# A change to a kernel

A Trainium2 kernel in raw Bass. Each change is traced through the code before it is run; then its result is given, and at the end why.

## The inputs

From the reference program:

~~~python
kernel_name = 'mk_recurrent_d1_jaxref_r4_34a3f0'
~~~

The reference program's inputs, by name, type and shape:

~~~text
L0_attn_x: float32 [4, 2048, 256]
L0_attn_Wq: float32 [256, 256]
L0_attn_bq: float32 [256]
L0_attn_Wk: float32 [256, 256]
L0_attn_bk: float32 [256]
L0_attn_Wv: float32 [256, 256]
L0_attn_bv: float32 [256]
L0_attn_gamma: float32 [1]
L0_ffn_w_gate: float32 [704, 256]
L0_ffn_w_up: float32 [704, 256]
L0_ffn_w_down: float32 [256, 704]
~~~

## The kernel

This version passes the check below. Parts that the changes do not touch are left out, as marked.

~~~python
from contextlib import ExitStack
import concourse.bass as bass
from concourse import mybir
from concourse.alu_op_type import AluOpType as ALU
ACT = mybir.ActivationFunctionType
AX = mybir.AxisListType
F32 = mybir.dt.float32
F16 = mybir.dt.float16
BF16 = mybir.dt.bfloat16
P = 128
D = 256
I = 704
BATCHES = 4
TOKENS = 2048
ROWS = BATCHES * TOKENS
PAIRS = ROWS // (2 * P)
PB = TOKENS // (2 * P)
# ... lines 18 to 20 left out
CH = I // 2
CB = CH // BLK
KD = D // P
# ... lines 24 to 27 left out
RING = 12
TRING = 14
GRING = 10
ENDS = PB - 1
LEADA, LEADB, LEADN, LEADT, LAGH, LAGE = 3, 2, 2, 1, 2, PB + 3
# ... lines 33 to 41 left out
def build(nc, x, Wq, bq, Wk, bk, Wv, bv, gamma, w_gate, w_up, w_down, out):
    xf = x.rearrange("b c d -> (b c) d").rearrange("(u p j) d -> u p (j d)", p=P, j=2)
    of = out.rearrange("b c d -> (b c) d").rearrange("(u p j) d -> u p (j d)", p=P, j=2)
    with ExitStack() as ctx:
# ... lines 46 to 51 left out
        GU = ps("GU", [P, 2, 2, 512])
        TR = ps("TR", [P, 2, 1024], F16)
        DS = ps("DS", [P, 512])
# ... lines 55 to 59 left out
        lift = sb("lift", [P, P], F16)
# ... lines 61 to 83 left out
        gring = sb("gring", [P, GRING, 2, D])
# ... lines 85 to 124 left out
        t1q, t1k, prod = HLs, As, wqkv
# ... lines 126 to 129 left out
        raw = sb("raw", [P, KD, D])
# ... lines 131 to 139 left out
        unm = sb("unm", [P, 1])
        Mx = sb("Mx", [P, 2, KD, D], F16)
        Rx = sb("Rx", [P, D], F16)
# ... lines 143 to 149 left out
        wraw = gring[:, :, :, :].rearrange("p a b c -> p (a b c)")[:, 0:GUR * D]
        draw = h[:, 0, :]
        spare = gring[:, :, :, :].rearrange("p a b c -> p (a b c)")[:, GUR * D:2 * GRING * D]
        w_t, w_T, w_g = ((a, b_, a) for a, b_ in ((ht, h[:, 1, :]), (hT, spare),
# ... lines 154 to 159 left out
        names = """consts ones table w_in0 w_in1 w_in2 small_w x_in0 x_in1 stats aggr var_m var_e rstd nb_d xs_done xhi
            xlo xamax xss_d xrr_d xs1_d xs2_d xt_d xT_d xw_d xg_d xhiq xloq x_tr x_ev gu_d sil_d h_d ham_d
            hss_d hrr_d hmx_d hbe_d hbq_d hs1_d hs2_d hun_d ht_d hT_d hw_d hg_d hhiq hloq hA_tr hB_tr hA_ev
            hB_ev down_d g_d s_d y_d o_d xe_in0 xe_in1 xend_in out_d0 out_d1 wamax wmaxd wmax_tr wtopd walld wbet wkapd wssd wrrd
            ws1d ws2d wtd wTd wwd wgd whid wlod dupd w_tr w_ev wd_ev a_tr a_ev wvs_mm wvs_ev bpre gram_d
            gram_e1 gram_e2 sum_rd sum_ev lh_tr G_ev t1_mm t1_ev prod1 prod_d col_mm norm_mm tcol_d
            nrm1 nrm2 row_ev inv_d n_tr n_ev raw_mm raw_ev cs_mm cs_ev pm_mm den1 den2 den3 den4 gt_d gi_d rt_d
            tmp_d mt_d mtop_d top_mm kap1 kap_d unm_d m_tr r_tr mhi_d rhi_d mats""".split()
        S = {n: sem(n) for n in names}
        def wait(eng, name, value):
            if not (isinstance(value, int) and value <= 0):
                eng.wait_ge(S[name], value)
        def ring(t, u, n):
            if isinstance(u, int):
                return t[:, u % n]
            k = t[:, bass.ds(u % n, 1)]
            dims = "b c" if len(t.shape) == 4 else "b c d"
            return k.rearrange(f"p a {dims} -> p (a b) {dims[2:]}")
        def rows(t, u):
            if isinstance(u, int):
                return t[u]
            return t[bass.ds(u.with_bounds(min_val=0, max_val=PAIRS - 1), 1)].rearrange("o p n -> p (o n)")
# ... lines 182 to 188 left out
            return ap.rearrange("p (n e) -> p n e", e=2)
        def spread(ap, blks):
# ... lines 191 to 207 stand in the diff
        def own_value(eng, value, low, high):
            r = eng.alloc_register()
            eng.reg_add(r, value, 0)
            return eng.snap(r, min_val=low, max_val=high)
        def batch_step(p):
            b = max(0, min(BATCHES - 1, (p - 4) // PB))
            return b, p - (b + 1) * PB + 3
        def drive(eng, iteration):
            for p in range(-LEADT, PB + 4):
                iteration(p, p % 2, *batch_step(p))
            with eng.Fori(1, BATCHES - 1) as b:
                for i in range(4, PB + 4):
                    later, step = batch_step(i)
                    iteration(b * PB + i, i % 2, b + later, step)
            for p in range((BATCHES - 1) * PB + 4, PAIRS + 1):
                iteration(p, p % 2, *batch_step(p))
            for p in range(PAIRS + 1, PAIRS + LAGE + 1):
                iteration(p, p % 2, *batch_step(p), tail=True, h_at=p if p == PAIRS + 1 else None)
        def active(p, tail, h_at):
            if tail:
                on = dict.fromkeys(("xf", "xa", "xb", "xn", "xt", "m", "mb"), False)
                return on | dict(h=h_at is not None, e=p - LAGE < PAIRS, o=True)
            if isinstance(p, int):
                has = lambda u: 0 <= u < PAIRS
                return dict(xf=has(p + LEADA + 1), xa=has(p + LEADA), xb=has(p + LEADB), xn=has(p + LEADN), xt=has(p + LEADT), m=has(p), mb=has(p - 1),
                            h=has(p - LAGH), e=has(p - LAGE), o=has(p - LAGE - 1))
            return dict.fromkeys(("xf", "xa", "xb", "xn", "xt", "m", "mb", "h", "e", "o"), True)
        def at_end(p):
# ... lines 236 to 246 stand in the diff
                out_.append((wraw[:, r0 * D:r1 * D], [paired(gun[q][:, r0 * D:r1 * D]) for q in range(2)], (r1 - r0) * XB))
            off = [0, 64]
# ... lines 249 to 252 left out
        def gate_up_copies(r):
            wview = wgu[:, :, :, :, :].rearrange("p q k m n -> p (q k) m n")
            tv = GU[:, r % 2, 0, :].rearrange("p (c n) -> p c n", c=4)
# ... lines 256 to 261 left out
        def down_slots(p, j):
            n = 2 * p + j if isinstance(p, int) else -1
            return list(enumerate(down_groups()))[2 * n:2 * n + 2] if 0 <= n < len(down_groups()) // 2 else []
# ... lines 265 to 275 left out
        def _(sp):
# ... lines 277 to 299 left out
            def iteration(p, k, b=0, i=-1, tail=False, h_at=None):
# ... lines 301 to 303 left out
                if isinstance(p, int) and p == PAIRS - 1:
                    for name, value in (("xs_done", PAIRS), ("xlo", PAIRS), ("xt_d", PAIRS), ("xg_d", PAIRS)):
                        sp.wait_ge(S[name], value)
                    for z in range(ENDS):
                        sp.dma_start(xend[z], rows(xf, PAIRS - ENDS + z)).then_inc(S["xend_in"], 16)
                if on["e"] and not (isinstance(p, int) and p - LAGE >= PAIRS - ENDS):
                    ke = (k + LAGE) % 2
                    sp.dma_start(xe[:, ke], rows(xf, p - LAGE)).then_inc(S[f"xe_in{ke}"], 16)
                if on["o"]:
                    e = p - LAGE - 1
                    wait(sp, "o_d", e + 1)
# ... lines 315 to 317 left out
            sp.wait_ge(S["out_d0"], 8 * PAIRS + 16)
            sp.wait_ge(S["out_d1"], 8 * PAIRS + 16)
        @block.gpsimd
        def _(pool):
# ... lines 322 to 331 left out
            def w_divide(z):
                src, _, blks = w_units()[z]
# ... lines 334 to 346 left out
            def x_low(p, k):
                u, q = p + LEADA, (k + LEADA) % 2
                wait(pool, "xhi", u + 1)
                slot = ring(xnat, u, RING)
                g.tensor_tensor(slot[:, :, D:2 * D], xs[:, q], slot[:, :, 0:D], ALU.subtract).then_inc(S["xlo"], 1)
            def x_divide(p, k):
                u, q = p + LEADA, (k + LEADA) % 2
                wait(pool, "xrr_d", u + 1)
                wait(pool, "xg_d", u - 1)
                g.tensor_tensor(paired_in_order(xt[:, q]), in_order(xs[:, q].rearrange("p j d -> p (j d)")),
                                spread_in_order(xrr[:, :], 2 * XB), ALU.mult).then_inc(S["xt_d"], 1)
            x_rstd(-3)
            w_divide(0)
            x_low(-3, 1)
            w_divide(1)
            x_divide(-3, 1)
            x_rstd(-2)
            w_divide(2)
            x_low(-2, 0)
            x_divide(-2, 0)
            x_rstd(-1)
            def norm_products(b):
                for z, (t1, wT) in enumerate(((t1q, wqT), (t1k, wkT))):
                    wait(pool, "t1_ev", 2 * b + 2)
# ... lines 371 to 373 left out
            def iteration(p, k, b=0, i=-1, tail=False, h_at=None):
                on = active(p, tail, h_at)
                if i == 3:
                    wait(pool, "gram_d", 2 * b + 2)
                if on["mb"]:
                    u, q = p - 1, (k + 1) % 2
                    wait(pool, "hrr_d", u + 1)
                    wait(pool, "hg_d", u)
# ... lines 382 to 393 stand in the diff
                    else:
# ... lines 395 to 404 stand in the diff
            drive(pool, iteration)
        @block.scalar
        def _(act):
            a = nc.scalar
            def w_abs(z):
                _, _, blks = w_units()[z]
# ... lines 411 to 419 left out
            def attention_weights_out():
                for i, dst in enumerate((wqT, wkT)):
# ... lines 422 to 425 left out
            def silu(p, j, c):
                n = 4 * p + 2 * j + c
                wait(act, "gu_d", n + 1)
                wait(act, "h_d", n - 1)
                if isinstance(n, int) and n == 0:
                    act.wait_ge(S["wkapd"], 1)
                a.activation(sil[:, c], GU[:, c, 0, 0:CH], ACT.Silu, scale=wkap[:, 0:1]).then_inc(S["sil_d"], 1)
            def hidden_out(p, j):
                n = 2 * (p - LAGH) + j
# ... lines 435 to 439 left out
            def xn_out(u, at, j, done):
                rows_ = ring(xnT, u, TRING)[:, j].rearrange("p (z m) t -> p z m t", m=KD)
# ... lines 442 to 445 left out
            def rows_out(p, k, j, n_on, e_on, b, i):
# ... lines 447 to 450 left out
                if not n_on:
# ... lines 452 to 458 stand in the diff
            def g_out(p, k, j, e_on):
                u = p - LAGH
# ... lines 461 to 467 stand in the diff
                u, q = p + LEADB, (k + LEADB) % 2
# ... lines 469 to 481 left out
            def x_high(p, k):
                u, q = p + LEADA, (k + LEADA) % 2
                wait(act, "xss_d", u + 1)
                wait(act, "xhiq", u - 1)
                a.copy(xs1[:, q], xss[:, q]).then_inc(S["xs1_d"], 1)
            def h_high(p, k):
# ... lines 488 to 491 left out
                wait(act, "g_d", 2 * (u - 1))
# ... lines 493 to 495 left out
                for j in range(2):
                    own = slice(j * HB, (j + 1) * HB)
                    a.activation(hs1[:, q, own], hss[:, own], ACT.Copy, scale=hbq[:, j:j + 1]).then_inc(S["hs1_d"], 1)
            def x_norm(p, k):
# ... lines 500 to 506 left out
                if isinstance(p, int) and p == 0:
# ... lines 508 to 511 left out
                a.copy(ring(xnat, u, RING)[:, :, 0:D], xs[:, q]).then_inc(S["xhi"], 1)
# ... lines 513 to 517 left out
            x_high(-3, 1)
# ... lines 519 to 524 left out
            for r in range(0, GUR, 2):
                gate_up_out(r)
                if r == 2:
                    x_high(-2, 0)
# ... lines 529 to 535 left out
            def iteration(p, k, b=0, i=-1, tail=False, h_at=None):
                on = active(p, tail, h_at)
                h_p = p if h_at is None else h_at
                if i == 3:
                    wait(act, "gram_d", 2 * b + 2)
                if on["xa"]:
# ... lines 542 to 545 left out
                if on["h"]:
                    hidden_out(h_p, 0)
                if on["xb"]:
                    x_abs(p, k)
                if on["m"]:
# ... lines 551 to 558 stand in the diff
                    h_abs(p)
                if on["xt"]:
                    rows_out(p, k, 0, on["xn"], on["e"], b, i)
                if on["h"]:
                    g_out(h_p, k, 0, on["e"])
                if on["m"]:
                    silu(p, 1, 0)
# ... lines 566 to 571 stand in the diff
                    rows_out(p, k, 1, on["xn"], on["e"], b, i)
                if on["h"]:
                    g_out(h_p, k, 1, on["e"])
# ... lines 575 to 579 left out
        def _(dve):
            v = nc.vector
            v.memset(ones32[:, :], 1.0).then_inc(S["ones"], 1)
            v.memset(lift[:, :], 0.0).then_inc(S["bpre"], 1)
            v.memset(Rx[:, :], 0.0).then_inc(S["bpre"], 1)
# ... lines 585 to 590 left out
            v.memset(lift[0:1, :], XSCALE).then_inc(S["bpre"], 1)
            v.memset(lift[32:33, :], XSCALE).then_inc(S["bpre"], 1)
# ... lines 593 to 600 left out
            def x_scales(p, k, part):
                u, q = p + LEADA, (k + LEADA) % 2
                if part == 0:
                    wait(dve, "xs_done", u + 1)
                    v.tensor_reduce(xam[:, :], xs[:, q].rearrange("p j (b k) -> p (j b) k", b=XB), AX.X, ALU.max, apply_absolute_value=True).then_inc(S["xamax"], 1)
                if part == 1:
                    wait(dve, "xamax", u + 1)
                    v.tensor_scalar(xss[:, q], xam[:, :], TIE / 6.0, 1e-12 * XSCALE, ALU.mult, ALU.max).then_inc(S["xss_d"], 1)
                if part == 2:
                    wait(dve, "xss_d", u + 1)
                    wait(dve, "xt_d", u)
                    v.reciprocal(xrr[:, :], xss[:, q]).then_inc(S["xrr_d"], 1)
                if part == 3:
                    wait(dve, "xs1_d", u + 1)
                    v.scalar_tensor_tensor(xs2[:, q], xss[:, q], 1.0, xs1[:, q], ALU.mult, ALU.subtract).then_inc(S["xs2_d"], 1)
            def x_round(p, k, part):
                u, q = p + LEADB, (k + LEADB) % 2
                if part == 0:
                    wait(dve, "xT_d", u + 1)
                    v.scalar_tensor_tensor(xt[:, q], xT[:, :], CUT, xt[:, q], ALU.max, ALU.subtract).then_inc(S["xw_d"], 1)
                if part == 1:
                    wait(dve, "xw_d", u + 1)
                    v.scalar_tensor_tensor(xg[:, :], xT[:, :], CUT, xt[:, q], ALU.max, ALU.subtract).then_inc(S["xg_d"], 1)
                if part == 2:
                    wait(dve, "xg_d", u + 1)
                    wait(dve, "xs2_d", u + 1)
                    wait(dve, "x_tr", 2 * (u - 1))
# ... lines 628 to 636 stand in the diff
                                       sil[:, c], ALU.mult, ALU.mult).then_inc(S["h_d"], 1)
            def h_scales(p, k, part):
                u, q = p, k
                if part == 0:
                    wait(dve, "h_d", 4 * u + 4)
                    v.tensor_reduce(per_block(ham[:, :]), paired_in_order(h[:, q]), AX.X, ALU.max,
                                    apply_absolute_value=True).then_inc(S["ham_d"], 1)
                if part == 1:
                    wait(dve, "ham_d", u + 1)
                    v.tensor_scalar(hss[:, :], ham[:, :], TIE / 6.0, 1e-12, ALU.mult, ALU.max).then_inc(S["hss_d"], 1)
                if part == 2:
                    wait(dve, "hss_d", u + 1)
                    v.reciprocal(hrr[:, q], hss[:, :]).then_inc(S["hrr_d"], 1)
            def h_parts(p, k, part):
                u, q = p - 1, (k + 1) % 2
                if part == 0:
                    wait(dve, "hun_d", u)
                    v.tensor_reduce(hmx[:, :], hss[:, :].rearrange("p (j b) -> p j b", j=2), AX.X, ALU.max).then_inc(S["hmx_d"], 1)
                if part == 1:
# ... lines 656 to 658 left out
                if part == 2:
                    wait(dve, "hs1_d", 2 * u + 2)
                    for j in range(2):
                        own = slice(j * HB, (j + 1) * HB)
                        v.scalar_tensor_tensor(hs2[:, q, own], hss[:, own], hbq[:, j:j + 1], hs1[:, q, own],
                                               ALU.mult, ALU.subtract).then_inc(S["hs2_d"], 1)
            def h_round(p, k, part):
                u, q = p - 1, (k + 1) % 2
                if part == 0:
                    wait(dve, "hT_d", u + 1)
                    v.scalar_tensor_tensor(ht[:, 0:2 * I], hT[:, 0:2 * I], CUT, ht[:, 0:2 * I], ALU.max, ALU.subtract).then_inc(S["hw_d"], 1)
                if part == 1:
                    wait(dve, "hw_d", u + 1)
                    v.scalar_tensor_tensor(hg[:, 0:2 * I], hT[:, 0:2 * I], CUT, ht[:, 0:2 * I], ALU.max, ALU.subtract).then_inc(S["hg_d"], 1)
                if part >= 2:
                    j = part - 2
                    wait(dve, "hg_d", u + 1)
                    wait(dve, "hs2_d", 2 * u + 2)
                    wait(dve, "hB_tr", 2 * (u - 1))
# ... lines 678 to 692 stand in the diff
                    m = int(step == "gram1")
                    wait(dve, "gram_d", 2 * b + m + 1)
# ... lines 695 to 698 left out
                    v.scalar_tensor_tensor(As[:, m, m * P:D], G[:, m * P:D], down, HLs[:, m, m * P:D],
                                           ALU.mult, ALU.add).then_inc(S["gram_e2"], 1)
                if step == "sums":
                    wait(dve, "x_ev", 2 * ((b + 1) * PB - 1))
# ... lines 703 to 705 left out
                if step == "turn":
                    wait(dve, "lh_tr", b + 1)
                    v.tensor_tensor(Gs[:, :, :], G[:, :].rearrange("p (k n) -> p k n", k=KD), As[:, :, :], ALU.add).then_inc(S["G_ev"], 1)
                if step in ("t1q", "t1k"):
                    i, t1 = (0, t1q) if step == "t1q" else (1, t1k)
# ... lines 711 to 715 left out
                    last.then_inc(S["t1_ev"], 1)
                if step == "cols":
                    wait(dve, "col_mm", b + 1)
                    v.tensor_tensor(tcol[:, :], G[:, 0:4], bcolc[:, :], ALU.add).then_inc(S["tcol_d"], 1)
                    v.tensor_tensor(tqrow[:, :], G[0:1, D:2 * D], cbq[:, :], ALU.add).then_inc(S["row_ev"], 1)
                    wait(dve, "tcol_d", b + 1)
                    v.tensor_tensor(nrm[:, :], tcol[:, :], bcol[:, :], ALU.mult).then_inc(S["nrm1"], 1)
                if step == "norms":
                    wait(dve, "norm_mm", b + 1)
                    wait(dve, "nrm1", b + 1)
                    v.tensor_tensor(nrm[:, :], G[:, 0:4], nrm[:, :], ALU.add).then_inc(S["nrm2"], 1)
                if step == "raw":
                    wait(dve, "inv_d", b + 1)
                    wait(dve, "raw_mm", b + 1)
                    for m in range(KD):
                        last = v.tensor_scalar(raw[:, m], G[:, m * D:(m + 1) * D], inv[:, 2 + m:3 + m], None, ALU.mult)
# ... lines 732 to 775 left out
                if step in ("high_low", "high_low_row"):
                    v.tensor_scalar(unm[:, :], ktop[:, :], 1.0 / (MTOP * XSCALE), None, ALU.mult).then_inc(S["unm_d"], 1)
# ... lines 778 to 780 left out
                    v.tensor_scalar(Mx[:, 0], gm, kap[:, 0:1], None, ALU.mult).then_inc(S["mhi_d"], 1)
                    wait(dve, "mhi_d", b + 1)
                    v.scalar_tensor_tensor(Mx[:, 1], gm, kap[:, 0:1], Mx[:, 0], ALU.mult, ALU.subtract).then_inc(S["mats"], 1)
                if step in ("row", "high_low_row"):
                    wait(dve, "r_tr", b + 1)
                    v.tensor_scalar(Rx[0:1, :], G[0:1, 0:D], kap[0:1, 0:1], None, ALU.mult).then_inc(S["rhi_d"], 1)
                    wait(dve, "rhi_d", b + 1)
                    v.scalar_tensor_tensor(Rx[32:33, :], G[0:1, 0:D], kap[0:1, 0:1], Rx[0:1, :], ALU.mult,
                                           ALU.subtract).then_inc(S["mats"], 1)
            def w_scales(z):
                src, _, blks = w_units()[z]
# ... lines 792 to 802 left out
            def w_parts():
                dve.wait_ge(S["wmax_tr"], 1)
                v.tensor_reduce(wtop[:, :], DS[0:2, 0:P], AX.X, ALU.max).then_inc(S["wtopd"], 1)
# ... lines 806 to 808 left out
                v.tensor_scalar(wbeta[:, :], DS[:, 0:2], 6e-12, 1.0 / WTOP, ALU.max, ALU.mult).then_inc(S["wbet"], 1)
# ... lines 810 to 822 left out
            def w_round(z):
                _, _, blks = w_units()[z]
# ... lines 825 to 836 left out
            def w_scaled(z):
                _, dst, blks = w_units()[z]
                dve.wait_ge(S["wgd"], z + 1)
                dve.wait_ge(S["ws2d"], z + 1)
                for part, scales, done in ((0, ws1, "whid"), (1, ws2, "wlod")):
                    v.tensor_tensor(dst[part], paired(w_g[z][:, 0:blks * BLK]),
# ... lines 843 to 848 left out
            for part in range(3):
                x_scales(-3, 1, part)
            w_scales(2)
            w_largest()
            x_scales(-3, 1, 3)
# ... lines 854 to 863 left out
            w_round(1)
            w_parts()
# ... lines 866 to 872 stand in the diff
                x_round(-2, 0, part)
# ... lines 874 to 886 left out
            def iteration(p, k, b=0, i=-1, tail=False, h_at=None):
                on = active(p, tail, h_at)
# ... lines 889 to 901 stand in the diff
                if on["xa"]:
                    x_scales(p, k, 0)
# ... lines 904 to 906 left out
                if on["mb"]:
                    h_parts(p, k, 0)
                if on["xf"]:
# ... lines 910 to 924 stand in the diff
                if on["mb"]:
                    h_parts(p, k, 2)
# ... lines 927 to 939 stand in the diff
                    h_round(p, k, 1)
                attention(1, 0)
# ... lines 942 to 955 stand in the diff
                    h_scales(p, k, 2)
            drive(dve, iteration)
        @block.tensor
        def _(pe):
# ... lines 960 to 963 left out
            t.transpose(DS[0:2, 0:P], wmax[:, :], id32[:, :]).then_inc(S["wmax_tr"], 1)
            pe.wait_ge(S["wtopd"], 2)
            t.matmul(DS[:, 0:2], ones32[0:2, :], wdiag[:, :], start=True, stop=True).then_inc(S["walld"], 1)
# ... lines 967 to 980 left out
            for r in range(GUR):
# ... lines 982 to 985 left out
                for q in range(2):
                    for c in range(KD):
                        z = q * KD + c
                        last = t.matmul(GU[:, r % 2, 0, z * P:(z + 1) * P], gun[q][:, r * D + c * P:r * D + (c + 1) * P],
# ... lines 990 to 1005 left out
            def hidden_transposes(p, k, j, c, x_on):
                u, q = p - LAGH, k
                n = 2 * u + j
                bank = (j + c) % 2
                if c == 0:
                    wait(pe, "hhiq", n + 1)
                    wait(pe, "hloq", n + 1)
                if (j, c) == (0, 0):
                    if isinstance(u, int) and u == 0:
                        pe.wait_ge(S["x_ev"], 2 * (LAGH + LEADT) - 1)
                    else:
                        wait(pe, "hB_ev", 2 * u)
                if (j, c) == (0, 1):
                    if isinstance(u, int) and u + LAGH + LEADT > PAIRS:
                        wait(pe, "hA_ev", 2 * u)
                    else:
                        wait(pe, "x_ev", 2 * (u + LAGH + LEADT))
                if (j, c) == (1, 0):
                    wait(pe, "hB_ev", 2 * u + 1)
                if (j, c) == (1, 1):
                    if x_on:
                        wait(pe, "x_ev", 2 * (u + LAGH + LEADT) + 1)
                    else:
                        wait(pe, "hA_ev", 2 * u + 1)
                for z in (range(6) if c == 0 else range(6, NCH)):
                    zz = z if c == 0 else z - 6
                    last = t.transpose(TR[:, bank, zz * P:(zz + 1) * P], hq[:, q, j, z * P:(z + 1) * P], id16[:, :])
                last.then_inc(S["hA_tr" if c == 0 else "hB_tr"], 1)
            def row_transposes(p, k, j, h_on, n_on):
# ... lines 1035 to 1039 left out
                if h_on:
                    wait(pe, "hA_ev", 2 * (p - LAGH) + 1 + j)
                if down_slots(p, j):
                    wait(pe, "w_ev", (GUR + 1) // 2 + 2 * (2 * p + j + 1))
                if isinstance(p, int) and p == 1 and j == 1:
                    wait(pe, "w_ev", (GUR + 1) // 2 + len(down_groups()))
                if isinstance(p, int) and p == -1:
# ... lines 1047 to 1054 left out
            def norm_transposes(u, j):
                slot = ring(xnat, u, RING)
# ... lines 1057 to 1102 stand in the diff
                tiles = TOKENS // P
                if step in ("gram0_first", "gram0_last", "gram1"):
                    first = b * PB if isinstance(b, int) else own_value(pe, b * PB, PB, (BATCHES - 1) * PB)
                    m = int(step == "gram1")
                    n0, n1 = {"gram0_first": (0, PB), "gram0_last": (PB, tiles), "gram1": (0, tiles)}[step]
                    wait(pe, "xlo", b * PB + n1 // 2)
                    wait(pe, "xhi", b * PB + n1 // 2)
                    wait(pe, *(("gram_e2", 2 * b + 1) if m else ("mats", 2 * b)))
                    for n in range(n0, n1):
                        x_ = tile(first, n)
                        last = t.matmul(G[:, m * P:2 * D], x_[:, m * P:(m + 1) * P], x_[:, m * P:2 * D],
                                        start=(n == 0), stop=(n == tiles - 1))
# ... lines 1115 to 1121 stand in the diff
                            last = t.transpose(G[:, k * D + c * P:k * D + (c + 1) * P], from_[:, c, k * P:(k + 1) * P], id32[:, :])
                    last.then_inc(S["lh_tr"], 1)
                if step in ("t1q", "t1k"):
                    wT = wqT if step == "t1q" else wkT
                    wait(pe, "G_ev", b + 1)
                    if step == "t1k":
                        wait(pe, "t1_ev", 2 * b + 1)
                    for m in range(KD):
                        for k in range(KD):
                            last = t.matmul(G[:, m * D:(m + 1) * D], Gs[:, k, m * P:(m + 1) * P], wT[:, k],
# ... lines 1132 to 1138 stand in the diff
                            for k in range(KD):
                                t.matmul(G[:, 2 * i + n:2 * i + n + 1], wT[:, k, n * P:(n + 1) * P], scol[:, k:k + 1],
                                         start=(k == 0), stop=(k == KD - 1))
                    for k in range(KD):
# ... lines 1143 to 1150 stand in the diff
                            last = t.matmul(G[:, 2 * i + n:2 * i + n + 1], prod[:, i, 0, n * P:(n + 1) * P], ones32[:, 0:1],
                                            start=True, stop=True)
                    last.then_inc(S["norm_mm"], 1)
                if step == "raw":
                    wait(pe, "nrm2", b + 1)
                    for m in range(KD):
                        for k in range(KD):
                            t.matmul(G[:, m * D:(m + 1) * D], wkT[:, k, m * P:(m + 1) * P], t1q[:, k], start=(k == 0), stop=False)
                        last = t.matmul(G[:, m * D:(m + 1) * D], bbc[0:1, 1, m * P:(m + 1) * P], tqrow[:, :], start=False, stop=True)
                    last.then_inc(S["raw_mm"], 1)
                if step == "tailor":
                    wait(pe, "raw_ev", b + 1)
                    for i in range(KD):
                        for m in range(KD):
                            last = t.matmul(G[:, 2 * i:2 * i + 2], raw[:, m, i * P:(i + 1) * P], wvx[:, m, D:D + 2],
                                            start=(m == 0), stop=(m == KD - 1))
                    last.then_inc(S["cs_mm"], 1)
                if step == "product":
                    wait(pe, "cs_ev", b + 1)
                    for i in range(KD):
                        for m in range(KD):
                            last = t.matmul(G[:, i * D:(i + 1) * D], raw[:, m, i * P:(i + 1) * P], wvx[:, m, 0:D],
                                            start=(m == 0), stop=(m == KD - 1))
                    last.then_inc(S["pm_mm"], 1)
                if step == "top":
                    wait(pe, "mtop_d", b + 1)
                    t.matmul(G[:, 0:1], ones32[:, :], mtop[:, :], start=True, stop=True).then_inc(S["top_mm"], 1)
                if step in ("high_low", "high_low_row"):
# ... lines 1179 to 1183 left out
                if step in ("row", "high_low_row"):
                    wait(pe, "mats", 2 * b + 1)
# ... lines 1186 to 1188 left out
            def iteration(p, k, b=0, i=-1, tail=False, h_at=None):
                on = active(p, tail, h_at)
                h_p = p if h_at is None else h_at
                def attention(j, c):
                    step = at_step(ASKS, ASKS_END, b, (i, j, c))
# ... lines 1194 to 1219 stand in the diff
                pe.wait_ge(S["xlo"], 1)
# ... lines 1221 to 1239 left out
~~~

## The check

Each version is built for the chip and then run in the instruction-level simulator with its race detector on. The run must end, and the outputs must be finite and agree with the reference within bounds. A version can fail by a data race, a semaphore race, a deadlock, NaN or inf, wrong values, a read of memory that it has not written, or a refusal by the build. The simulator fills memory that was never written with NaN and refuses most reads of bytes that still belong to an earlier tile.

## Change 1, to the kernel above

~~~diff
--- before.py
+++ after.py
@@ -191,17 +191,17 @@
             return ap.rearrange("p (n o e) -> p n o e", o=1, e=2).broadcast_to([P, blks // 2, BLK, 2])
         def spread_in_order(ap, blks):
             return ap.rearrange("p (n e o) -> p n e o", o=1, e=2).broadcast_to([P, blks // 2, 2, BLK])
-        ASKS = {(-1, 1, 2): "gram0_first", (0, 0, 1): "gram0_last", (0, 1, 2): "gram1", (1, 1, 0): "turn",
-                (2, 0, 0): "t1q", (2, 1, 0): "t1k", (3, 0, 0): "cols", (3, 0, 2): "norms", (3, 1, 2): "raw",
-                (4, 0, 2): "tailor", (4, 1, 2): "product", (5, 1, 0): "top", (5, 1, 2): "high_low", (6, 0, 1): "row"}
-        ANSWERS = {(0, 1, 0): "gram0", (1, 0, 0): "sums", (1, 0, 1): "gram1", (1, 1, 1): "turn", (2, 0, 2): "t1q",
-                   (2, 1, 1): "t1k", (3, 0, 1): "cols", (3, 1, 1): "norms", (4, 0, 1): "raw", (4, 1, 0): "tailor",
-                   (5, 0, 1): "product", (5, 1, 1): "top", (6, 0, 0): "high_low", (6, 0, 1): "row"}
-        ASKS_END = {(-1, 1, 2): "gram0_first", (0, 0, 0): "gram0_last", (0, 1, 0): "gram1", (1, 0, 1): "turn",
-                    (1, 1, 1): "t1q", (2, 0, 0): "t1k", (2, 0, 2): "cols", (2, 1, 1): "norms", (3, 0, 0): "raw",
+        ASKS = {(-1, 1, 2): "gram0_first", (0, 0, 1): "gram0_last", (0, 1, 2): "gram1", (1, 0, 2): "cols",
+                (1, 1, 1): "turn", (2, 0, 1): "t1q", (2, 1, 0): "t1k", (3, 0, 2): "norms", (3, 1, 2): "raw",
+                (4, 0, 2): "tailor", (4, 1, 2): "product", (5, 0, 2): "top", (5, 1, 2): "high_low", (6, 0, 1): "row"}
+        ANSWERS = {(0, 1, 0): "gram0", (1, 0, 0): "sums", (1, 0, 1): "gram1", (1, 1, 0): "cols", (1, 1, 2): "turn",
+                   (2, 0, 2): "t1q", (2, 1, 1): "t1k", (3, 1, 0): "norms", (4, 0, 1): "raw", (4, 1, 0): "tailor",
+                   (5, 0, 1): "product", (5, 1, 0): "top", (6, 0, 0): "high_low", (6, 0, 1): "row"}
+        ASKS_END = {(-1, 1, 2): "gram0_first", (0, 0, 0): "gram0_last", (0, 1, 0): "gram1", (1, 0, 1): "cols",
+                    (1, 1, 0): "turn", (1, 1, 1): "t1q", (2, 0, 0): "t1k", (2, 1, 1): "norms", (3, 0, 0): "raw",
                     (3, 0, 2): "tailor", (3, 1, 1): "product", (4, 0, 0): "top", (5, 1, 2): "high_low_row"}
-        ANSWERS_END = {(0, 0, 2): "gram0", (0, 1, 2): "gram1", (1, 0, 0): "sums", (1, 1, 0): "turn", (1, 1, 2): "t1q",
-                       (2, 0, 1): "t1k", (2, 1, 0): "cols", (2, 1, 2): "norms", (3, 0, 1): "raw", (3, 1, 0): "tailor",
+        ANSWERS_END = {(0, 0, 2): "gram0", (0, 1, 2): "gram1", (1, 0, 0): "sums", (1, 0, 2): "cols", (1, 1, 1): "turn",
+                       (1, 1, 2): "t1q", (2, 0, 1): "t1k", (2, 1, 2): "norms", (3, 0, 1): "raw", (3, 1, 0): "tailor",
                        (3, 1, 2): "product", (4, 0, 1): "top", (5, 1, 2): "high_low_row"}
         def at_step(table, table_end, b, at):
             return (table_end if isinstance(b, int) and b == BATCHES - 1 else table).get(at)
@@ -236,11 +236,17 @@
             return isinstance(p, int) and p - LAGE - 1 >= PAIRS - ENDS
         def end_row(p):
             return xend[p - (LAGE + 1) - (PAIRS - ENDS)]
-        def pending(p):
-            before = active(p - 1, False, None)
-            return before["e"] and before["m"]
-        def s_bank(k, j, m_on):
-            return DS[:, D:2 * D] if m_on else GU[:, j, k, 0:D]
+        def s_beside(p, j, tail):
+            if tail:
+                return False
+            on = active(p if j else p - 1, False, None)
+            return on["e"] and on["m"]
+        def s_spare(c, m=1):
+            return GU[:, c, m, CH:CH + P]
+        def last_halves(j, i):
+            return j == 0 and i == 6
+        def s_place(p, k, j):
+            return (p - LAGE, (k + LAGE) % 2, 0) if j else (p - 1 - LAGE, (k + 1 + LAGE) % 2, 1)
         def w_units():
             out_ = []
             for r0, r1 in ((0, R0), (R0, GUR)):
@@ -382,12 +388,9 @@
                     g.tensor_tensor(paired(ht[:, 0:2 * I]), paired(h[:, q]), spread(hrr[:, q], 4 * CB),
                                     ALU.mult).then_inc(S["ht_d"], 1)
                 last_batch = isinstance(b, int) and b == BATCHES - 1
-                if on["xa"]:
-                    x_low(p, k)
-                    x_divide(p, k)
                 if on["o"]:
                     e, ko = p - LAGE - 1, (k + LAGE + 1) % 2
-                    wait(pool, "y_d", 2 * e + 2)
+                    wait(pool, "y_d", 4 * e + 4)
                     if at_end(p):
                         pool.wait_ge(S["xend_in"], 16 * ENDS)
                         g.tensor_tensor(end_row(p), y[:, ko], end_row(p), ALU.add).then_inc(S["o_d"], 1)
@@ -395,10 +398,18 @@
                         wait(pool, f"xe_in{ko}", 8 * (e - ko) + 16)
                         wait(pool, f"out_d{ko}", 8 * (e - ko) + 16)
                         g.tensor_tensor(o[:, ko], y[:, ko], xe[:, ko], ALU.add).then_inc(S["o_d"], 1)
+                if on["xa"]:
+                    if on["mb"]:
+                        wait(pool, "hw_d", p)
+                    x_low(p, k)
                 if on["xf"]:
                     x_rstd(p + 1)
                 if i == 2:
                     norm_products(b)
+                if on["xa"]:
+                    if on["mb"]:
+                        wait(pool, "hloq", 2 * p)
+                    x_divide(p, k)
                 if i == (2 if last_batch else 3):
                     wait(pool, "nrm2", b + 1)
                     g.tensor_tensor(inv[:, :], nrm[:, :], half[:, :], ALU.pow).then_inc(S["inv_d"], 1)
@@ -452,7 +463,7 @@
                     last.then_inc(S["x_ev"], 1)
                     return
                 if e_on:
-                    wait(act, "s_d", 2 * (p - LAGE))
+                    wait(act, "s_d", 4 * (p - LAGE - 1) + 2 + 2 * j)
                 if i == 1 and j == 0:
                     wait(act, "sum_ev", b + 1)
                 xn_out(p + LEADN, (i + PB - 1) % PB * 2, j, "x_ev")
@@ -461,7 +472,7 @@
                 wait(act, "hun_d", u + 1)
                 wait(act, "down_d", 2 * u + j + 1)
                 if e_on:
-                    wait(act, "y_d", 2 * (p - LAGE))
+                    wait(act, "y_d", 4 * (p - LAGE - 1) + 2 + 2 * j)
                 a.activation(ring(gring, u, GRING)[:, j], DS[:, 0:D], ACT.Silu,
                              scale=hun[:, (k - LAGH) % 2, j:j + 1]).then_inc(S["g_d"], 1)
             def x_abs(p, k):
@@ -551,8 +562,6 @@
                     silu(p, 0, 1)
                 if on["mb"]:
                     h_high(p, k)
-                if on["xa"]:
-                    x_high(p, k)
                 if on["xf"]:
                     x_stats(p + 1)
                 if on["mb"]:
@@ -566,6 +575,8 @@
                 down_out(p, 1)
                 if on["h"]:
                     hidden_out(h_p, 1)
+                if on["xa"]:
+                    x_high(p, k)
                 if on["m"]:
                     silu(p, 1, 1)
                 if on["xt"]:
@@ -628,9 +639,11 @@
                     for part_, scales, done in ((1, xs1, "xhiq"), (0, xs2, "xloq")):
                         v.tensor_tensor(xq[:, q, :, part_], paired(xg[:, :]), spread(scales[:, q], 2 * XB),
                                         ALU.mult).then_inc(S[done], 1)
-            def h_mul(p, k, j, c):
+            def h_mul(p, k, j, c, i):
                 n = 4 * p + 2 * j + c
                 wait(dve, "sil_d", n + 1)
+                if s_beside(p, j, False):
+                    wait(dve, "s_d", n - 4 * LAGE - 1 + (c == 0 and last_halves(j, i)))
                 if j == 0 and c == 0:
                     wait(dve, "ht_d", p - 1)
                 v.scalar_tensor_tensor(h[:, k, (2 * j + c) * CH:(2 * j + c + 1) * CH], GU[:, c, 1, 0:CH], wkap[:, 0:1],
@@ -678,15 +691,25 @@
                     for at, scales, done in ((I, hs1, "hhiq"), (0, hs2, "hloq")):
                         v.tensor_tensor(paired(hq[:, q, j, at:at + I]), paired(hg[:, j * I:(j + 1) * I]),
                                         spread(scales[:, q, j * HB:(j + 1) * HB], HB), ALU.mult).then_inc(S[done], 1)
-            def e_mul(p, k, j, m_on):
+            def e_half(p, k, j, c, last=False):
+                e, q, row = s_place(p, k, j)
+                n = 4 * e + 2 * row + c
+                wait(dve, "s_d", 4 * e + 4 if last else n + 1)
+                wait(dve, "g_d", 2 * e + row + 1)
+                if row == 0 and c == 0:
+                    wait(dve, "o_d", e - 1)
+                v.scalar_tensor_tensor(y[:, q, row * D + c * P:row * D + (c + 1) * P],
+                                       s_spare(0, 1 - c) if last else s_spare(c), unm[:, 0:1],
+                                       ring(gring, e, GRING)[:, row, c * P:(c + 1) * P], ALU.mult, ALU.mult).then_inc(S["y_d"], 1)
+            def e_mul(p, k, j):
                 e = p - LAGE
                 n = 2 * e + j
-                wait(dve, "s_d", n + 1)
+                wait(dve, "s_d", 2 * n + 2)
                 wait(dve, "g_d", n + 1)
                 if j == 0:
                     wait(dve, "o_d", e - 1)
-                v.scalar_tensor_tensor(y[:, (k + LAGE) % 2, j * D:(j + 1) * D], s_bank(k, j, m_on), unm[:, 0:1],
-                                       ring(gring, e, GRING)[:, j], ALU.mult, ALU.mult).then_inc(S["y_d"], 1)
+                v.scalar_tensor_tensor(y[:, (k + LAGE) % 2, j * D:(j + 1) * D], GU[:, j, k, 0:D], unm[:, 0:1],
+                                       ring(gring, e, GRING)[:, j], ALU.mult, ALU.mult).then_inc(S["y_d"], 2)
             def answer(b, step):
                 down = 1.0 / XSCALE ** 2
                 if step in ("gram0", "gram1"):
@@ -866,7 +889,7 @@
             w_scaled(0)
             w_scaled(1)
             gate_up_out(1)
-            for part in range(4):
+            for part in range(3):
                 x_scales(-2, 0, part)
             gate_up_out(3)
             for part in range(3):
@@ -889,13 +912,15 @@
                 def attention(j, c):
                     step = at_step(ANSWERS, ANSWERS_END, b, (i, j, c))
                     if step in ("high_low", "high_low_row"):
-                        wait(dve, "y_d", 2 * b * PB)
+                        wait(dve, "y_d", 4 * b * PB)
                     if step:
                         answer(b, step)
                 if on["m"]:
-                    h_mul(p, k, 0, 0)
-                if not tail and pending(p):
-                    e_mul(p - 1, 1 - k, 1, True)
+                    h_mul(p, k, 0, 0, i)
+                if s_beside(p, 0, tail):
+                    e_half(p, k, 0, 0, last_halves(0, i))
+                if s_beside(p, 0, tail) and last_halves(0, i):
+                    e_half(p, k, 0, 1, True)
                 attention(0, 0)
                 if on["xf"]:
                     x_front(p + 1, 1 - k)
@@ -910,15 +935,13 @@
                     x_var()
                 if on["mb"]:
                     h_parts(p, k, 1)
-                if on["xa"]:
-                    x_scales(p, k, 1)
                 attention(0, 1)
                 if on["m"]:
-                    h_mul(p, k, 0, 1)
-                if on["xa"]:
-                    x_scales(p, k, 2)
+                    h_mul(p, k, 0, 1, i)
+                if s_beside(p, 0, tail) and not last_halves(0, i):
+                    e_half(p, k, 0, 1)
                 if on["e"] and not on["m"]:
-                    e_mul(p, k, 0, False)
+                    e_mul(p, k, 0)
                 attention(0, 2)
                 if on["xb"]:
                     x_round(p, k, 0)
@@ -927,13 +950,17 @@
                 if on["xb"]:
                     x_round(p, k, 1)
                 if on["xa"]:
-                    x_scales(p, k, 3)
+                    x_scales(p, k, 1)
+                if on["xb"]:
+                    x_scales(p - 1, 1 - k, 3)
                 if on["mb"]:
                     h_round(p, k, 0)
+                if on["xa"]:
+                    x_scales(p, k, 2)
                 if on["m"]:
-                    h_mul(p, k, 1, 0)
-                if on["e"] and on["m"]:
-                    e_mul(p, k, 0, True)
+                    h_mul(p, k, 1, 0, i)
+                if s_beside(p, 1, tail):
+                    e_half(p, k, 1, 0)
                 if on["xb"]:
                     x_round(p, k, 2)
                 if on["mb"]:
@@ -942,14 +969,16 @@
                 if on["mb"]:
                     h_round(p, k, 2)
                 if on["m"]:
-                    h_mul(p, k, 1, 1)
+                    h_mul(p, k, 1, 1, i)
+                if s_beside(p, 1, tail):
+                    e_half(p, k, 1, 1)
                 attention(1, 1)
                 if on["mb"]:
                     h_round(p, k, 3)
                 if on["m"]:
                     h_scales(p, k, 0)
                 if on["e"] and not on["m"]:
-                    e_mul(p, k, 1, False)
+                    e_mul(p, k, 1)
                 attention(1, 2)
                 if on["m"]:
                     h_scales(p, k, 1)
@@ -1057,46 +1086,58 @@
                 for z in range(4):
                     last = t.transpose(TR[:, j, (4 + z) * P:(5 + z) * P], slot[:, j, z * P:(z + 1) * P], id16[:, :])
                 return last
-            def gate_up(p, k, j, c):
+            def gate_up(p, k, j, c, s_on, b, i):
                 n = 4 * p + 2 * j + c
                 if c == 0:
                     wait(pe, "x_ev", 2 * p + 1 + j)
                 wait(pe, "h_d", n - 1)
+                if s_on:
+                    wait(pe, "y_d", n - 4 * LAGE - 3 + ((i, j, c) == (6, 1, 0)))
+                if s_on and c == 0 and last_halves(j, i):
+                    s_half(p, k, j, 1, b, i)
                 terms = [(0, 0), (1, 0), (1, 1)]
-                for i, (a_, b_) in enumerate(terms):
+                for z, (a_, b_) in enumerate(terms):
                     for kc in range(KD):
                         for m in range(2):
                             last = t.matmul(GU[:, c, m, 0:CH], xqT[:, k, j, 2 * a_ + kc], wgu[:, b_, kc, 2 * m + c],
-                                            start=(i == 0 and kc == 0), stop=(i == 2 and kc == KD - 1))
+                                            start=(z == 0 and kc == 0), stop=(z == 2 and kc == KD - 1))
                 last.then_inc(S["gu_d"], 1)
-            def down_product(p, k, j, m_on):
+            def down_product(p, k, j):
                 n = 2 * (p - LAGH) + j
                 wait(pe, "hA_ev", n + 1)
                 wait(pe, "hB_ev", n + 1)
                 wait(pe, "g_d", n)
-                wait(pe, "y_d", 2 * (min(p, PAIRS) if isinstance(p, int) else p) - 2 * LAGE + (j if m_on else 0))
                 for z in range(NCH):
                     t.matmul(DS[:, 0:D], hqT[:, j, z], wdT[:, z], start=(z == 0), stop=False)
                 for z in range(LOCH + 1):
                     last = t.matmul(DS[:, 0:D], hqT[:, j, LOCH + z], wdT[:, NCH + z], start=False, stop=(z == LOCH))
                 last.then_inc(S["down_d"], 1)
-            def s_product(p, k, j, b, first, m_on):
-                e = p - LAGE
-                n = 2 * e + j
-                bank = s_bank(k, j, m_on)
-                if m_on:
-                    wait(pe, "g_d", 2 * (p - LAGH) + j + 1)
-                elif p == PAIRS:
-                    pe.wait_ge(S["h_d"], 4 * PAIRS)
-                else:
-                    wait(pe, "y_d", n - 3)
-                if first:
-                    wait(pe, "mats", 2 * b + 2)
+            def s_terms(bank, e, j, columns, inc):
                 slot = ring(xnT, e, TRING)
                 for i, (a_, b_) in enumerate(((1, 0), (0, 0), (0, 1))):
                     for kc in range(KD):
-                        t.matmul(bank, slot[:, j, 2 * a_ + kc], Mx[:, b_, kc], start=(i == 0 and kc == 0), stop=False)
-                t.matmul(bank, lift[:, :], Rx[:, :], start=False, stop=True).then_inc(S["s_d"], 1)
+                        t.matmul(bank, slot[:, j, 2 * a_ + kc], Mx[:, b_, kc, columns], start=(i == 0 and kc == 0), stop=False)
+                t.matmul(bank, lift[:, :], Rx[:, columns], start=False, stop=True).then_inc(S["s_d"], inc)
+            def s_half(p, k, j, c, b, i):
+                e, _, row = s_place(p, k, j)
+                if last_halves(j, i):
+                    s_terms(s_spare(0, 1 - c), e, row, slice(c * P, (c + 1) * P), 1)
+                    return
+                if (i, j, c) == (6, 1, 0):
+                    wait(pe, "mats", 2 * b + 2)
+                if not active(p, False, None)["m"]:
+                    wait(pe, "h_d", 4 * PAIRS - 1 + c)
+                    wait(pe, "y_d", 4 * e + c + 1)
+                s_terms(s_spare(c), e, row, slice(c * P, (c + 1) * P), 1)
+            def s_product(p, k, j, b, first):
+                e = p - LAGE
+                n = 2 * e + j
+                if p == PAIRS:
+                    pe.wait_ge(S["h_d"], 4 * PAIRS)
+                wait(pe, "y_d", 2 * (n - 3) if p > PAIRS + 1 else 4 * (PAIRS - LAGE))
+                if first:
+                    wait(pe, "mats", 2 * b + 2)
+                s_terms(GU[:, j, k, 0:D], e, j, slice(0, D), 2)
             def tile(first, n):
                 return ring(xnat, first + n // 2, RING)[:, n % 2]
             def ask(b, step):
@@ -1115,7 +1156,8 @@
                     if n1 == tiles:
                         last.then_inc(S["gram_d"], 1)
                 if step == "turn":
-                    wait(pe, "gram_e2", 2 * b + 2)
+                    wait(pe, "nrm1", b + 1)
+                    wait(pe, "row_ev", b + 1)
                     for k in range(KD):
                         for c in range(KD):
                             from_ = As if (k, c) == (1, 0) else HLs
@@ -1132,7 +1174,7 @@
                                             start=(k == 0), stop=(k == KD - 1))
                     last.then_inc(S["t1_mm"], 1)
                 if step == "cols":
-                    wait(pe, "t1_ev", 2 * b + 2)
+                    wait(pe, "gram_e2", 2 * b + 2)
                     wait(pe, "sum_ev", b + 1)
                     for i, wT in enumerate((wqT, wkT)):
                         for n in range(KD):
@@ -1143,8 +1185,7 @@
                         last = t.matmul(G[0:1, D:2 * D], scol[:, k:k + 1], wqT[:, k], start=(k == 0), stop=(k == KD - 1))
                     last.then_inc(S["col_mm"], 1)
                 if step == "norms":
-                    wait(pe, "nrm1", b + 1)
-                    wait(pe, "row_ev", b + 1)
+                    wait(pe, "t1_ev", 2 * b + 2)
                     wait(pe, "prod_d", 2 * b + 2)
                     for i in range(2):
                         for n in range(KD):
@@ -1194,26 +1235,27 @@
                     if step:
                         ask(b, step)
                 for j in range(2):
+                    s_on = s_beside(p, j, tail)
                     if on["m"]:
-                        gate_up(p, k, j, 0)
-                    if j == 0 and not tail and pending(p):
-                        s_product(p - 1, 1 - k, 1, b, False, True)
-                    if j == 1 and on["e"] and on["m"]:
-                        s_product(p, k, 0, b, i == 6, True)
+                        gate_up(p, k, j, 0, s_on, b, i)
+                    if s_on:
+                        s_half(p, k, j, 0, b, i)
                     down_transposes(p, j)
                     if on["h"]:
                         hidden_transposes(h_p, k, j, 0, on["xt"])
                         hidden_transposes(h_p, k, j, 1, on["xt"])
                     attention(j, 0)
                     if on["m"]:
-                        gate_up(p, k, j, 1)
+                        gate_up(p, k, j, 1, s_on, b, i)
+                    if s_on and not last_halves(j, i):
+                        s_half(p, k, j, 1, b, i)
                     if on["xt"]:
                         row_transposes(p, k, j, on["h"], on["xn"])
                     attention(j, 1)
                     if on["h"]:
-                        down_product(h_p, k, j, on["m"])
+                        down_product(h_p, k, j)
                     if on["e"] and not on["m"]:
-                        s_product(p, k, j, b, i == 6 and j == 0, False)
+                        s_product(p, k, j, b, i == 6 and j == 0)
                     attention(j, 2)
             for j in range(2):
                 pe.wait_ge(S["xhi"], 1)
~~~

### Trace

1. Diff hunks, in order.
   - Step tables: `cols` moves ahead of `turn`, `top` moves earlier, and `norms` is answered at (3,1,0).
   - Helpers: `s_beside`, `s_spare` (GU[:, c, m, 352:480]), `last_halves`, `s_place`.
   - Pool: the output add waits `y_d` 4e+4 and runs before `x_low` and `x_divide`, which gain waits on `hw_d` and `hloq`.
   - ACT: new `s_d`/`y_d` values in `rows_out`/`g_out`; `x_high` moves later.
   - DVE: `h_mul` gains an `s_d` wait; `e_half` is new; `e_mul` increments by 2; `x_scales` parts 1, 2 and 3 move, part 3 into the next iteration.
   - PE: `gate_up` gains a `y_d` wait; `down_product` loses one; `s_half`, `s_terms` and `s_product` are new or rewritten; `turn`, `cols` and `norms` change waits.

2. Constants. PB = 8, PAIRS = 32, LAGE = 11, CH = 352. The spare columns end at 480 of 512, so each lies inside one 2 KiB bank (c, m), shared with gate/up columns 0:352.

3. Does the spare half destroy the gate/up sums in its bank? `start=True` clears `has_written` over the whole bank but leaves the data, as the Trainium skill's PSUM page states. `gate_up` closes its group before `s_half(c)` starts in bank (c,1), and PE matmuls complete in program order. In the i == 6 case, the half in (0,0) is finished before `gate_up` starts there; its data stays. No group is open across another's start.

4. Does DVE read bank (c,1) while PE writes the spare half? The PSUM page calls this a collision at disjoint columns too.
   - `h_mul` waits `s_d` n − 45. For j=1, n = 4p+2+c, giving 4p−43+c. `s_place` gives e = p−11, row 0, index 4p−44+c, so the wait covers it exactly.
   - For j=0, n = 4p+c, giving 4p−45+c; the index is 4(p−12)+2+c = 4p−46+c, covered.
   - At i == 6, j=0, c=0 the added 1 gives 4p−44, both halves.
   - First trip p=11, j=1: n=46, wait 1. Correct.

5. Does `gate_up` overwrite a bank `e_half` still reads? It waits `y_d` n−47. For j=0 the previous user is p−1, j=1, index 4(p−12)+c; its count 4p−47+c equals n−47. For j=1 it is 4p−46+c, with count 4p−45+c, again n−47. At (6,1,0) both earlier halves sat in banks (0,1) and (0,0); the wait becomes 4p+2−46 = 4p−44, both read. First values at p=11 are 0, with nothing earlier to protect.

6. ACT `silu` reads (0,0), which also holds the c=1 half at i == 6. `e_half(..., 1, True)` follows `h_mul(p, k, 0, 0, i)`, which waited `sil_d` n+1, so that silu has finished. The next silu there needs a `gate_up` that waits for both `y_d` counts. The early `s_half` in (0,0) comes after `wait(pe, "h_d", n - 1)`, so the older silu and h_mul are done. No overlap.

7. Batch turnover. Step 6 is p = 8b+11, where j=0 serves e = 8b−1, row 1. Both halves are multiplied before `attention(0, 0)`, whose `high_low` waits `y_d` 32b = 4(8b−1)+4. Mx, Rx and unm are therefore free. The new batch's `s_half` at (6,1,0) waits `mats` 2b+2; DVE supplies those at (6,0,0) and (6,0,1), which need only PE work issued earlier. No cycle.

8. End of gate/up. At p=32, j=0, `s_beside` looks at p=31 and is true. `s_half` waits `h_d` 127+c and `y_d` 81+c, the last readers of (c,1). `s_product` then waits `h_d` 128 and `y_d` 84, all through e=20. At p=33 it uses banks (0,1), (1,1): 84 suffices. At p=34, n=46, bank (0,0) was used by n=42, needing 2·43 = 86 = 2(46−3). With `e_mul` adding 2, `high_low_row` at p=34 waits 96, reached by e=23 just before it.

9. Ring reuse. `rows_out` overwrites xnT slot of p+2−14 = p−12, row j; `s_d` 4(p−12)+2+2j covers that row. `g_out` overwrites gring slot p−2−10 = p−12, row j; `y_d` has the same form. For y, `o_d` e−1 frees pair e−2. The `s_half` of row 1 is issued in PE's j=0 phase and ACT needs it only at j=1, so no circle forms. The wait removed from `down_product` guarded DS[:, D:2D] in the shared bank; no printed loop access uses that half now.

10. Attention order on G.
   - `cols` waits `gram_e2` 2b+2 and `sum_ev`; its answer reads G into tcol and tqrow, then raises `nrm1`. `turn` waits `nrm1` and `row_ev`, so both G reads are over, and HLs/As were already awaited by PE at `cols`.
   - `norms` waits `t1_ev` 2b+2 before overwriting G, and `prod_d`. `raw` needs tqrow, awaited at `turn`.
   - Last batch: `cols` asked (1,0,1) after sums at (1,0,0), answered (1,0,2); `turn` asked (1,1,0), answered (1,1,1); `norms` asked (2,1,1), with `prod` from Pool at i=2, which depends on the t1k answer at (2,0,1). Each of these asks precedes its answer.

11. Can Pool's new waits lock? `hw_d` p and `hloq` 2p come from DVE's `h_round` of u = p−1 in the same iteration. That needs `hT_d`, whose Pool input ht is issued at the top of iteration p. `x_scales(p, k, 2)` waits `xt_d` p+3, supplied by Pool's iteration p−1. `norm_products` waits on DVE steps that need no later Pool work of that iteration. At p=1 the counts are 1 and 2, correct. The full ACT chain for xT is left out.

12. Delayed `x_scales(p-1, 1 - k, 3)` handles pair p+2, before `x_round` part 2 waits `xs2_d` for p+2. The prologue's range(3) drops pair 1's part 3, which p=−1 then does. xss has two slots, and pair p+3 written earlier in the iteration uses the other slot. `x_high` pair p+3 waits `xhiq` p+2, freeing xs1.

13. Forecast: the riskiest access is the spare half sharing bank (c,1) with `h_mul`; the `s_d` wait in `h_mul` and the `y_d` wait in `gate_up` close both directions, including the i == 6 exception. What remains is the risk in unprinted lines on Pool and ACT; a pass is expected.

Verdict before the run: it passes the check (chance of passing: 86 in 100).

### Result

The version passed the check. It also gave the right result on a Trainium2 chip.

## Why change 1 passed

A near version deadlocked:

~~~text
DeadlockException: Deadlock detected!
simulate(): machine quiescent with 10 timeline(s) still parked — deadlock:
  Core 0: DVE waits for an instruction of its own.
  The program has branches, so an instruction said to be still to come may never run.
  Core 0: DVE is stuck at I-5601 (TensorScalarPtr, kernel.py:797): y_d (Sem156) is 31 and must be >= 32. DVE I-4429 (TensorScalarPtr, kernel.py:699) adds 1 on each pass of its loop, and DVE is stuck in that loop at I-5601; 71 more instructions would add to it.
[cut]
~~~

From that version to this one (the hunks that bear on the fault; 4 others are left out):

~~~diff
--- before.py
+++ after.py
@@ -242,6 +242,8 @@
             on = active(p if j else p - 1, False, None)
             return on["e"] and on["m"]
-        def s_spare(c):
-            return GU[:, c, 1, CH:CH + P]
+        def s_spare(c, m=1):
+            return GU[:, c, m, CH:CH + P]
+        def last_halves(j, i):
+            return j == 0 and i == 6
         def s_place(p, k, j):
             return (p - LAGE, (k + LAGE) % 2, 0) if j else (p - 1 - LAGE, (k + 1 + LAGE) % 2, 1)
@@ -638,9 +640,9 @@
                         v.tensor_tensor(xq[:, q, :, part_], paired(xg[:, :]), spread(scales[:, q], 2 * XB),
                                         ALU.mult).then_inc(S[done], 1)
-            def h_mul(p, k, j, c):
+            def h_mul(p, k, j, c, i):
                 n = 4 * p + 2 * j + c
                 wait(dve, "sil_d", n + 1)
                 if s_beside(p, j, False):
-                    wait(dve, "s_d", n - 4 * LAGE - 1)
+                    wait(dve, "s_d", n - 4 * LAGE - 1 + (c == 0 and last_halves(j, i)))
                 if j == 0 and c == 0:
                     wait(dve, "ht_d", p - 1)
@@ -690,12 +692,13 @@
                         v.tensor_tensor(paired(hq[:, q, j, at:at + I]), paired(hg[:, j * I:(j + 1) * I]),
                                         spread(scales[:, q, j * HB:(j + 1) * HB], HB), ALU.mult).then_inc(S[done], 1)
-            def e_half(p, k, j, c):
+            def e_half(p, k, j, c, last=False):
                 e, q, row = s_place(p, k, j)
                 n = 4 * e + 2 * row + c
-                wait(dve, "s_d", n + 1)
+                wait(dve, "s_d", 4 * e + 4 if last else n + 1)
                 wait(dve, "g_d", 2 * e + row + 1)
                 if row == 0 and c == 0:
                     wait(dve, "o_d", e - 1)
-                v.scalar_tensor_tensor(y[:, q, row * D + c * P:row * D + (c + 1) * P], s_spare(c), unm[:, 0:1],
+                v.scalar_tensor_tensor(y[:, q, row * D + c * P:row * D + (c + 1) * P],
+                                       s_spare(0, 1 - c) if last else s_spare(c), unm[:, 0:1],
                                        ring(gring, e, GRING)[:, row, c * P:(c + 1) * P], ALU.mult, ALU.mult).then_inc(S["y_d"], 1)
             def e_mul(p, k, j):
@@ -914,7 +917,9 @@
                         answer(b, step)
                 if on["m"]:
-                    h_mul(p, k, 0, 0)
+                    h_mul(p, k, 0, 0, i)
                 if s_beside(p, 0, tail):
-                    e_half(p, k, 0, 0)
+                    e_half(p, k, 0, 0, last_halves(0, i))
+                if s_beside(p, 0, tail) and last_halves(0, i):
+                    e_half(p, k, 0, 1, True)
                 attention(0, 0)
                 if on["xf"]:
@@ -933,6 +938,6 @@
                 attention(0, 1)
                 if on["m"]:
-                    h_mul(p, k, 0, 1)
-                if s_beside(p, 0, tail):
+                    h_mul(p, k, 0, 1, i)
+                if s_beside(p, 0, tail) and not last_halves(0, i):
                     e_half(p, k, 0, 1)
                 if on["e"] and not on["m"]:
@@ -1088,11 +1093,13 @@
                 wait(pe, "h_d", n - 1)
                 if s_on:
-                    wait(pe, "y_d", n - 4 * LAGE - 3)
+                    wait(pe, "y_d", n - 4 * LAGE - 3 + ((i, j, c) == (6, 1, 0)))
+                if s_on and c == 0 and last_halves(j, i):
+                    s_half(p, k, j, 1, b, i)
                 terms = [(0, 0), (1, 0), (1, 1)]
-                for i, (a_, b_) in enumerate(terms):
+                for z, (a_, b_) in enumerate(terms):
                     for kc in range(KD):
                         for m in range(2):
                             last = t.matmul(GU[:, c, m, 0:CH], xqT[:, k, j, 2 * a_ + kc], wgu[:, b_, kc, 2 * m + c],
-                                            start=(i == 0 and kc == 0), stop=(i == 2 and kc == KD - 1))
+                                            start=(z == 0 and kc == 0), stop=(z == 2 and kc == KD - 1))
                 last.then_inc(S["gu_d"], 1)
             def down_product(p, k, j):
@@ -1114,4 +1121,7 @@
             def s_half(p, k, j, c, b, i):
                 e, _, row = s_place(p, k, j)
+                if last_halves(j, i):
+                    s_terms(s_spare(0, 1 - c), e, row, slice(c * P, (c + 1) * P), 1)
+                    return
                 if (i, j, c) == (6, 1, 0):
                     wait(pe, "mats", 2 * b + 2)
@@ -1237,6 +1247,6 @@
                     attention(j, 0)
                     if on["m"]:
-                        gate_up(p, k, j, 1, s_on)
-                    if s_on:
+                        gate_up(p, k, j, 1, s_on, b, i)
+                    if s_on and not last_halves(j, i):
                         s_half(p, k, j, 1, b, i)
                     if on["xt"]:
~~~

The easiest place to break was the batch turnover in DVE's stream. At step 6, `high_low` in `attention(0, 0)` overwrites `unm` and `Mx`, so it first waits `wait(dve, "y_d", 4 * b * PB)`, until the previous batch's last half is multiplied.

The first real wait comes with b = 1 at p = 19: y_d 32. There `s_place` gives e = 7, row 1, whose halves bring the count to 31 and 32. In the near version the c = 1 half was multiplied only after `attention(0, 1)`, behind the waiting instruction on the same in-order queue. The message shows that: DVE "waits for an instruction of its own", with y_d 31 of 32.

The passing version issues `e_half(p, k, 0, 1, True)` before `attention(0, 0)`, and skips the later call with `not last_halves(0, i)`. PE produces that half early too: `gate_up` calls `s_half(p, k, j, 1, b, i)` before its own matmuls, into `s_spare(0, 1 - c)`, bank (0,0).

That bank is safe because `gate_up` has waited `h_d` n − 1 before that call, `silu` waits for the `gu_d` that follows it, the `e_half` comes after an `h_mul` that waited for that `silu`, and the later `gate_up` at (6,1,0) waits `y_d` 4p − 44. The c = 0 half now comes second, into bank (0,1), which `h_mul` reads, so `h_mul` waits `s_d` 4p − 44, the count of both halves. The deciding rule comes from the code and the message: an instruction cannot wait for an increment behind it on its own in-order queue.

The trace in hindsight. The forecast was right. Step 7 decided it: 32b = 4(8b − 1) + 4, with both halves multiplied before `attention(0, 0)`. Steps 4 to 6 closed the bank sharing that the move creates; their counts n − 45, n − 47 and 4p − 44 recount correctly. Step 13 ranked the bank (c,1) sharing as riskiest; the near run instead failed at the order step 7 had checked. 

Step 11 left the full ACT chain for `xT` open, and step 13 the unprinted Pool and ACT lines. The result shows that no deadlock or detected race arose from them in the simulator run; the chip run gave the right result in its own right. Step 12's two `xss` slots rest on the index `q`, the allocation being left out.

To carry over. When one product is split into halves that increment a counter, check that every half a later wait on the same in-order engine counts is issued before that wait, at the batch turnover too, and that its producer's bank is guarded in both directions.
